# A change to a kernel

A Trainium2 kernel in raw Bass. Each change is traced through the code before it is run; then its result is given, and at the end why.

## The inputs

From the reference program:

~~~python
kernel_name = 'mk_flamingo_gated_d1_seqx_r8_68d43a'
~~~

The reference program's inputs, by name, type and shape:

~~~text
x: float32 [32, 128, 128]
ctx_1024: float32 [32, 128, 128]
g_xattn: float32 [1]
g_ffn: float32 [1]
L0_xattn_Wq: float32 [128, 128]
L0_xattn_bq: float32 [128]
L0_xattn_Wk: float32 [128, 128]
L0_xattn_bk: float32 [128]
L0_xattn_Wv: float32 [128, 128]
L0_xattn_bv: float32 [128]
L0_xattn_Wo: float32 [128, 128]
L0_xattn_bo: float32 [128]
L0_ffn_w_gate: int32 [384, 128]
L0_ffn_w_up: int32 [384, 128]
L0_ffn_w_down: int32 [128, 384]
~~~

## The kernel

This version passes the check below. Parts that the changes do not touch are left out, as marked.

~~~python
from contextlib import ExitStack
import concourse.bass as bass
from concourse import mybir
F32 = mybir.dt.float32
F32R = mybir.dt.float32r
BF16 = mybir.dt.bfloat16
I32 = mybir.dt.int32
ALU = mybir.AluOpType
ACT = mybir.ActivationFunctionType
AX = mybir.AxisListType.X
D = 128
S = 128
HD = 8
GRP = 4
HPG = 4
HEADS = GRP * HPG
ROWS = HPG * HD
NSLOT = 3
KROWS = NSLOT * ROWS
SEQ = 2
T = SEQ * S
HID_T = 3
PAIRS = HEADS // 2
VW = HD + 1
EPS = 1e-5
W_SCALE = 1.0 / 127.0
LEAD = 5
SCORE_SCALE = float(HD) ** -0.5
DMA = 16
HI = 0
LO = {"q": 2, "k": 1}
COPY = {"q": 1, "k": 2}
class Step:
    def __init__(self, i, p, blocks):
        self.i, self.p, self.blocks = i, p, blocks
        self.n = 2 * i + p
    def block(self, k):
        return 2 * self.i + (self.p + k)
    def par(self, k):
        return (self.p + k) % 2
    def half(self, k):
        return self.i + (self.p + k) // 2
    def has(self, k):
        return not isinstance(self.n, int) or 0 <= self.n + k < self.blocks
def build(nc, x, ctx_in, g_xattn, g_ffn, Wq, bq, Wk, bk, Wv, bv, Wo, bo, w_gate, w_up, w_down, out):
    NB = x.shape[0] // SEQ
    x_v = x.rearrange("(n b) t c -> n t b c", b=SEQ)
    c_v = ctx_in.rearrange("(n b) t c -> n t b c", b=SEQ)
    out_v = out.rearrange("(n b) t c -> n t b c", b=SEQ)
    with ExitStack() as stack:
        def sb(name, shape, dt=F32):
            return stack.enter_context(nc.sbuf_tensor(name, shape, dt))
        totals = {}
        def sem(name, total):
            s = stack.enter_context(nc.semaphore(name))
            totals[s] = total
            return s
        def wait(eng, s, count):
            if isinstance(count, int):
                count = min(count, totals[s])
                if count <= 0:
                    return
            eng.wait_ge(s, count)
        w_nat = sb("w_nat", [D, 4, D])
# ... lines 65 to 67 left out
        dn_nat = sb("dn_nat", [D, HID_T, D])
        wqT, wkT, wvT, woT = (sb(n, [D, D]) for n in ("wqT", "wkT", "wvT", "woT"))
        guT = sb("guT", [D, 2, HID_T, D])
        dnT = sb("dnT", [D, HID_T, D])
        ident = sb("ident", [D, D])
        ident_bf = sb("ident_bf", [D, D], BF16)
        head_sel = sb("head_sel", [D, HEADS, D], BF16)
        b_row = sb("b_row", [1, 2, D])
        b_row_p = sb("b_row_p", [1, 2, D])
        b_col = sb("b_col", [D, 2])
        b_grp = sb("b_grp", [ROWS, 2, GRP])
        one = sb("one", [1, 1])
        bv_col = sb("bv_col", [D, 1])
        bv_wide = sb("bv_wide", [D, D])
        bo_all = sb("bo_all", [D, D])
        gates = sb("gates", [D, 2])
        tanh_x = sb("tanh_x", [D, 1])
# ... lines 85 to 88 left out
        x_in = sb("x_in", [S, 2, SEQ, D])
        c_in = sb("c_in", [S, 2, SEQ, D])
        x_res = sb("x_res", [S, 2, SEQ, D])
# ... lines 92 to 97 left out
        k_new = sb("k_new", [KROWS, GRP, T], F32R)
        plain = {w: sb(f"{w}_plain", [KROWS, 2, GRP, T], F32R) for w in "qk"}
        wide = {w: sb(f"{w}_wide", [KROWS, 2, GRP, HPG, T], F32R) for w in "qk"}
# ... lines 101 to 103 left out
        neg_max_T = sb("neg_max_T", [D, SEQ, S], BF16)
        probs = sb("probs", [S, 2, HPG * S])
        o_raw = sb("o_raw", [D, 2, 2, S])
        o_inv = sb("o_inv", [S, 2, 2, GRP])
        o_tok = sb("o_tok", [S, D])
        oT = sb("oT", [D, S])
        x1 = sb("x1", [S, 2, SEQ, D])
        xn2 = sb("xn2", [S, SEQ, D])
        xn2T = sb("xn2T", [D, T])
        th = sb("th", [D, HID_T, T])
        up = sb("up", [D, HID_T, T])
# ... lines 115 to 117 left out
        def bank(name):
            return stack.enter_context(nc.psum_tensor(name, [128, 512], F32))
        ps_a = bank("ps_a")
        ps_b = bank("ps_b")
        ps_o = bank("ps_o")
        ps_t = bank("ps_t")
        ps_s = bank("ps_s")
        ps_k = bank("ps_k")
        ps_q = bank("ps_q")
        ps_m = bank("ps_m")
        ffn_bank = [ps_m, ps_k, ps_m]
        ps_s_bf = ps_s[:, :].bitcast(BF16)
        BT = NB * SEQ
        w_attn_in = sem("w_attn_in", 4 * DMA)
        w_ffn_in = sem("w_ffn_in", 3 * DMA)
        small_in = sem("small_in", 6 * DMA)
        x_loaded = [sem(f"x_loaded{i}", NB // 2 * DMA) for i in range(2)]
        c_loaded = [sem(f"c_loaded{i}", NB // 2 * DMA) for i in range(2)]
        res_loaded = [sem(f"res_loaded{i}", NB // 2 * DMA) for i in range(2)]
        WD = HPG * DMA
        k_copied = sem("k_copied", NB * DMA)
        plain_landed = {w: [sem(f"{w}_plain_landed{i}", NB // 2 * DMA) for i in range(2)] for w in "qk"}
        wide_landed = {w: [sem(f"{w}_wide_landed{i}", NB // 2 * WD) for i in range(2)] for w in "qk"}
        stored = [sem(f"stored{i}", NB // 2 * DMA) for i in range(2)]
        ident_set = sem("ident_set", 3)
        cleared = {"k": sem("k_cleared", 2), "q": sem("q_cleared", 2)}
        rows_set = sem("rows_set", 3)
        consts_set = sem("consts_set", 6)
        ffn_w_f32 = sem("ffn_w_f32", 2)
        tanh_ready = sem("tanh_ready", 2)
        attn_w_turned = sem("attn_w_turned", 1)
        attn_w_ready = sem("attn_w_ready", 6)
# ... lines 150 to 155 left out
        b_done = sem("b_done", BT * GRP)
# ... lines 157 to 167 left out
        xn2_turned = sem("xn2_turned", NB)
        max_T_ready = sem("max_T_ready", BT)
# ... lines 170 to 174 left out
        hi_ready = {w: sem(f"{w}_hi_ready", NB * GRP) for w in "qk"}
# ... lines 176 to 181 left out
        lo_ready = {w: sem(f"{w}_lo_ready", NB * GRP) for w in "qk"}
# ... lines 183 to 186 left out
        o_inv_done = sem("o_inv_done", 2 * BT)
        o_tok_ready = sem("o_tok_ready", 2 * BT)
        x1_ready = sem("x1_ready", BT)
# ... lines 190 to 193 left out
        xn2_ready = sem("xn2_ready", NB)
        res_ready = sem("res_ready", NB)
        h_ready = sem("h_ready", NB * HID_T)
        def run(eng, step, first, last, loop_first, loop_last):
            for n in range(first, loop_first):
                step(Step(n // 2, n % 2, NB))
            with eng.Fori(loop_first // 2, (loop_last + 1) // 2) as i:
                for p in range(2):
                    step(Step(i, p, NB))
            for n in range(loop_last + 1, last + 1):
                step(Step(n // 2, n % 2, NB))
        FIRST, LAST = -3, NB + 2
        LOOP_FIRST, LOOP_LAST = 6, NB - 5
        block = stack.enter_context(nc.Block())
        @block.sync
        def _(sp):
            def load_inputs(st, k):
                n, p = st.block(k), st.par(k)
                wait(sp, xn_ready, n - 1)
                sp.dma_start(x_in[:, p], x_v[n]).then_inc(x_loaded[p], DMA)
                wait(sp, xc_turned, n - 1)
                sp.dma_start(c_in[:, p], c_v[n]).then_inc(c_loaded[p], DMA)
            def load_residual(st):
                if st.has(1):
                    wait(sp, x1_ready, SEQ * st.n)
                    sp.dma_start(x_res[:, st.par(1)], x_v[st.block(1)]).then_inc(res_loaded[st.par(1)], DMA)
            def step(st):
                n, p = st.n, st.p
                if st.has(-3):
                    wait(sp, x2_ready, n - 2)
                    sp.dma_start(out_v[st.block(-3)], x2[:, st.par(-3)]).then_inc(stored[st.par(-3)], DMA)
                def widen(w, src):
                    if isinstance(n, int) and n < 0:
                        wait(sp, cleared[w], n + 3)
                    for j in range(HPG):
                        sp.dma_start(wide[w][j:KROWS:HPG, p, :, j, :].bitcast(F32),
                                     src[j:KROWS:HPG].bitcast(F32)).then_inc(wide_landed[w][p], DMA)
                def copy_slot(w, tile, landed):
                    sp.dma_start(tile[ROWS * COPY[w]:ROWS * (COPY[w] + 1)].bitcast(F32),
                                 tile[0:ROWS].bitcast(F32)).then_inc(landed, DMA)
                if st.has(2):
                    wait(sp, lo_ready["k"], GRP * (n + 3))
                    copy_slot("k", k_new, k_copied)
                    wait(sp, k_copied, DMA * (n + 3))
                    widen("k", k_new[:, :, :])
                if st.has(4):
                    load_inputs(st, 4)
                load_residual(st)
                if st.has(2):
                    wait(sp, b_done, 8 * (n + 1))
                    sp.dma_start(plain["k"][:, p].bitcast(F32), k_new[:, :, :].bitcast(F32)
                                 ).then_inc(plain_landed["k"][p], DMA)
                    wait(sp, lo_ready["q"], GRP * (n + 3))
                    copy_slot("q", plain["q"][:, p], plain_landed["q"][p])
                    wait(sp, plain_landed["q"][p], DMA * (st.half(2) + 1))
                    widen("q", plain["q"][:, p])
            load_inputs(Step(0, 0, NB), 0)
            sp.dma_start(w_nat[:, 0, :], Wq).then_inc(w_attn_in, DMA)
            sp.dma_start(w_nat[:, 1, :], Wk).then_inc(w_attn_in, DMA)
            sp.dma_start(w_nat[:, 2, :], Wv).then_inc(w_attn_in, DMA)
            sp.dma_start(w_nat[:, 3, :], Wo).then_inc(w_attn_in, DMA)
            sp.dma_start(b_row[:, 0, :], bq.unsqueeze(0)).then_inc(small_in, DMA)
            sp.dma_start(b_row[:, 1, :], bk.unsqueeze(0)).then_inc(small_in, DMA)
            sp.dma_start(bv_col[:, :], bv.unsqueeze(1)).then_inc(small_in, DMA)
            sp.dma_start(bo_all[:, :], bo.partition_broadcast(D)).then_inc(small_in, DMA)
            sp.dma_start(gates[:, 0:1], g_xattn.partition_broadcast(D)).then_inc(small_in, DMA)
            sp.dma_start(gates[:, 1:2], g_ffn.partition_broadcast(D)).then_inc(small_in, DMA)
            sp.dma_start(gu_int[:, 0], w_gate.rearrange("(t p) d -> p t d", p=D)).then_inc(w_ffn_in, DMA)
            sp.dma_start(gu_int[:, 1], w_up.rearrange("(t p) d -> p t d", p=D)).then_inc(w_ffn_in, DMA)
            sp.dma_start(dn_int[:, :, :], w_down.rearrange("p (t d) -> p t d", t=HID_T)).then_inc(w_ffn_in, DMA)
            run(sp, step, FIRST, LAST, LOOP_FIRST, LOOP_LAST)
            for p in range(2):
                sp.wait_ge(stored[p], NB // 2 * DMA)
        @block.gpsimd
        def _(pool):
            def normalise(which, src, dst, ready, n):
                wait(pool, var_ready[which], n + 1)
                pool.tensor_tensor(rstd[:, which, :], var_eps[:, which, :], neg_half[:, :],
                                   ALU.pow).then_inc(rstd_done[which], 1)
                wait(pool, rstd_done[which], n + 1)
                pool.tensor_tensor(dst[:, :, :], src,
                                   mean_var[:, which, :, 0].unsqueeze(2).to_broadcast([S, SEQ, D]),
                                   ALU.subtract).then_inc(centred[which], 1)
                wait(pool, centred[which], n + 1)
                pool.tensor_tensor(dst[:, :, :], dst[:, :, :],
                                   rstd[:, which, :].unsqueeze(2).to_broadcast([S, SEQ, D]),
                                   ALU.mult).then_inc(ready, 1)
            def step(st):
                n = st.n
                if st.has(3):
                    wait(pool, xc_turned, n + 3)
                    normalise(0, x_in[:, st.par(3)], xn, xn_ready, st.block(3))
                if st.has(0):
                    wait(pool, res_loaded[st.par(0)], DMA * (st.half(0) + 1))
                    pool.tensor_tensor(x_res[:, st.p], x_res[:, st.p],
                                       out_bias[:, :].unsqueeze(1).to_broadcast([S, SEQ, D]),
                                       ALU.add).then_inc(res_ready, 1)
                if st.has(-2):
                    for c in range(HID_T):
                        at = HID_T * (n - 2) + c
                        wait(pool, gated_done, at + 1)
                        wait(pool, down_done, n - 2)
                        pool.tensor_tensor(hT[:, c, :], gated[:, c, :], up[:, c, :], ALU.mult).then_inc(h_ready, 1)
                if st.has(-1):
                    wait(pool, xn2_turned, n - 1)
                    normalise(1, x1[:, st.par(-1)], xn2, xn2_ready, st.block(-1))
            pool.memset(ident[:, :], 0.0).then_inc(ident_set, 1)
            pool.wait_ge(ident_set, 1)
            pool.affine_select(out=ident[:, :], in_=ident[:, :], compare_op=ALU.not_equal, fill=1.0, base=0,
                               pattern=[[-1, D]], channel_multiplier=1).then_inc(ident_set, 1)
            pool.memset(neg_half[:, :], -0.5).then_inc(ident_set, 1)
            pool.wait_ge(ident_set, 3)
            pool.memset(wide["q"][:, 0].bitcast(F32), 0.0).then_inc(cleared["q"], 1)
            step(Step(-2, 1, NB))
            step(Step(-1, 0, NB))
            pool.memset(wide["q"][:, 1].bitcast(F32), 0.0).then_inc(cleared["q"], 1)
            step(Step(-1, 1, NB))
            pool.wait_ge(bias_ready, 1)
            run(pool, step, 0, LAST, LOOP_FIRST, LOOP_LAST)
        @block.vector
        def _(dve):
            def moments(which, src, m, used):
                wait(dve, used, m)
                for b in range(SEQ):
                    dve.bn_stats(stats[:, which, b, :], src[:, b, :]).then_inc(stats_done[which], 1)
                wait(dve, stats_done[which], SEQ * (m + 1))
                dve.memset(wait_word[:, :], 0.0)
                for b in range(SEQ):
                    dve.bn_aggr(mean_var[:, which, b, :], stats[:, which, b, :]).then_inc(mean_var_done[which], 1)
                wait(dve, mean_var_done[which], SEQ * (m + 1))
                dve.tensor_scalar(var_eps[:, which, :], mean_var[:, which, :, 1], EPS, None,
                                  ALU.add).then_inc(var_ready[which], 1)
            def step(st):
                n, p = st.n, st.p
                for u in range(8):
# ... lines 329 to 344 left out
                    if u == 1 and st.has(-3):
                        wait(dve, down_done, n - 2)
                        wait(dve, stored[st.par(-3)], DMA * st.half(-3))
                        dve.tensor_tensor(x2[:, st.par(-3)], ps_m[:, 0:T].rearrange("p (s d) -> p s d", s=SEQ),
                                          x1[:, st.par(-3)], ALU.add).then_inc(x2_ready, 1)
                    if g == 1 and st.has(-1):
                        wait(dve, proj_done, seq - 1)
                        wait(dve, res_ready, n)
                        wait(dve, x2_ready, n - 2)
                        dve.tensor_tensor(x1[:, st.par(-1), b, :], ps_s[:, 0:D], x_res[:, st.par(-1), b, :],
                                          ALU.add).then_inc(x1_ready, 1)
                    if g == 2 and st.has(b - 1):
# ... lines 357 to 361 left out
                        for i in range(2):
                            dve.reciprocal(o_inv[:, i], o_v[:, :, i, :, VW * i + HD]).then_inc(o_inv_done, 1)
                        wait(dve, o_inv_done, 2 * t + 2)
                        wait(dve, otok_turned, t)
                        for i in range(2):
                            dve.tensor_tensor(tok_v[:, :, :, i, :], o_v[:, :, i, :, VW * i:VW * i + HD],
                                              o_inv[:, i].unsqueeze(3).to_broadcast([S, 2, GRP, HD]),
                                              ALU.mult).then_inc(o_tok_ready, 1)
                    if split:
                        wait(dve, max_done, GRP * (nxt + 1))
                        wait(dve, max_turned, nxt)
                        dve.tensor_copy(neg_max_bf[:, 0, :], neg_max[:, ahead % 2, :]).then_inc(max_hi, 1)
                    if u in (4, 5, 6) and st.has(-2):
# ... lines 375 to 377 left out
                        dve.scalar_tensor_tensor(out=gated[:, u - 4, :], in0=th[:, u - 4, :], scalar=1.0,
                                                 in1=ffn_bank[u - 4][:, 0:T], op0=ALU.add,
                                                 op1=ALU.mult).then_inc(gated_done, 1)
                    if u == 5 and st.has(-1):
                        wait(dve, x1_ready, SEQ * n)
                        moments(1, x1[:, st.par(-1)], n - 1, xn2_ready)
                    for w, c, src, tile, at in (("k", 1, ps_k, k_new, (2, 2, 3, 3)),
                                                ("q", 0, ps_q, plain["q"][:, p], (4, 4, 7, 7))):
# ... lines 386 to 398 left out
            dve.memset(ps_o[:, :], 0.0).then_inc(consts_set, 1)
            dve.memset(v_ones[:, :, :, :, :], 1.0).then_inc(consts_set, 1)
            dve.memset(neg_max_T[:, :, :], 0.0).then_inc(consts_set, 1)
            dve.wait_ge(ident_set, 2)
            dve.tensor_copy(ident_bf[:, :], ident[:, :]).then_inc(consts_set, 1)
            dve.wait_ge(consts_set, 5)
            dve.tensor_tensor(head_sel[:, :, :], ident_bf[:, 0:HEADS].unsqueeze(2).to_broadcast([D, HEADS, D]),
                              ident_bf[:, HEADS:2 * HEADS].unsqueeze(2).to_broadcast([D, HEADS, D]),
                              ALU.add).then_inc(consts_set, 1)
            dve.wait_ge(small_in, 6 * DMA)
            for w in range(2):
                dve.tensor_copy(b_row_p[:, w, :].rearrange("p (g d j) -> p g j d", g=GRP, d=HD),
                                b_row[:, w, :].rearrange("p (g j d) -> p g j d", g=GRP, d=HD)
                                ).then_inc(rows_set, 1)
            dve.tensor_copy(bv_wide[:, :], bv_col[:, 0:1].to_broadcast([D, D])).then_inc(rows_set, 1)
            dve.memset(wide["k"][:, 0].bitcast(F32), 0.0).then_inc(cleared["k"], 1)
            dve.wait_ge(attn_w_turned, 1)
            dve.wait_ge(tanh_ready, 2)
            for w, wT in enumerate((wqT, wkT)):
                dve.tensor_copy(wT[:, :].rearrange("p (g d j) -> p g j d", g=GRP, d=HD),
                                ps_k[:, D * w:D * (w + 1)].rearrange("p (g j d) -> p g j d", g=GRP, d=HD)
                                ).then_inc(attn_w_ready, 1)
            dve.tensor_copy(wvT[:, :], ps_k[:, 2 * D:3 * D]).then_inc(attn_w_ready, 1)
            dve.tensor_scalar(woT[:, :], ps_k[:, 3 * D:4 * D], tanh_x[:, :], None, ALU.mult).then_inc(attn_w_ready, 1)
            dve.tensor_copy(b_col[:, :], ps_m[:, 0:2]).then_inc(attn_w_ready, 1)
            dve.tensor_copy(b_grp[:, :, :], ps_m[0:ROWS, 2:2 + 2 * GRP].rearrange("p (w g) -> p w g", w=2)
                            ).then_inc(attn_w_ready, 1)
            dve.wait_ge(bias_summed, 1)
            dve.scalar_tensor_tensor(out=out_bias[:, :], in0=bo_all[:, :], scalar=tanh_x[:, :], in1=ps_a[:, 0:D],
                                     op0=ALU.mult, op1=ALU.add).then_inc(bias_ready, 1)
            step(Step(-2, 1, NB))
            step(Step(-1, 0, NB))
            dve.wait_ge(ffn_w_turned, 1)
            dve.tensor_scalar(dnT[:, :, :], ps_t[:, 0:HID_T * D].rearrange("p (t d) -> p t d", t=HID_T),
                              tanh_f[:, :], 0.5, ALU.mult, ALU.mult).then_inc(dn_w_ready, 1)
            dve.memset(wide["k"][:, 1].bitcast(F32), 0.0).then_inc(cleared["k"], 1)
            run(dve, step, -1, LAST, LOOP_FIRST, LOOP_LAST)
        @block.scalar
        def _(act):
            def step(st):
                n, p = st.n, st.p
                for u in range(8):
# ... lines 441 to 465 left out
                    if g == 3 and st.has((b + 1) // SEQ):
                        wait(act, max_turned, seq + 2)
                        wait(act, b_done, GRP * seq)
                        act.copy(neg_max_T[0:2 * HEADS, 1 - b, :], ps_s_bf[0:2 * HEADS, 0:S]).then_inc(max_T_ready, 1)
# ... lines 470 to 491 left out
                    if u in (2, 3) and st.has(2):
                        wait(act, q_done, n + 3)
                        wait(act, a_done, 8 * (n + 1))
                        for gg in (0, 1) if u == 2 else (2, 3):
                            rows = slice(ROWS * gg, ROWS * (gg + 1))
                            act.activation(plain["q"][0:ROWS, p, gg, :], ps_q[rows, 0:T], ACT.Identity,
                                           bias=b_col[rows, 0:1]).then_inc(hi_ready["q"], 1)
            act.wait_ge(small_in, 6 * DMA)
            act.activation(tanh_x[:, :], gates[:, 0:1], ACT.Tanh).then_inc(tanh_ready, 1)
            act.activation(tanh_f[:, :], gates[:, 1:2], ACT.Tanh).then_inc(tanh_ready, 1)
            act.wait_ge(w_ffn_in, 3 * DMA)
            act.activation(gu_nat[:, :, :, :], gu_int[:, :, :, :], ACT.Copy, scale=W_SCALE).then_inc(ffn_w_f32, 1)
            act.activation(dn_nat[:, :, :], dn_int[:, :, :], ACT.Copy, scale=W_SCALE).then_inc(ffn_w_f32, 1)
            act.wait_ge(consts_set, 6)
            act.wait_ge(attn_w_ready, 6)
            step(Step(-2, 1, NB))
            step(Step(-1, 0, NB))
# ... lines 509 to 514 left out
        def _(pe):
            def values(n, b, g, par):
                seq = SEQ * n + b
                wait(pe, exp_done, GRP * seq + g + 1)
                if g == 0:
                    wait(pe, o_raw_ready, seq)
                    wait(pe, v_ready, n + 1)
                for jj in range(2):
                    pair = 2 * g + jj
                    r, c = pair // GRP, pair % GRP
                    mm = pe.matmul(ps_o[32 * c:32 * c + 2 * VW, r * 2 * S:(r + 1) * 2 * S],
                                   v_ones[:, par, b, 2 * pair:2 * pair + 2, :],
                                   probs[:, g % 2, jj * 2 * S:(jj + 1) * 2 * S], start=True, stop=True)
                mm.then_inc(av_done, 1)
# ... lines 529 to 541 left out
            def step(st):
                n, p = st.n, st.p
                for u in range(8):
# ... lines 545 to 550 left out
                    if st.has(0):
# ... lines 552 to 554 left out
                        wait(pe, exp_done, slot)
                        pe.matmul(ps_b[:, :], plain["k"][:, p, g, b * S:(b + 1) * S],
                                  wide["q"][:, p, g, :, b * S:(b + 1) * S],
                                  start=True, stop=False, skip_group_check=True)
                        wait(pe, max_T_ready, seq + 1)
                        for j in range(HPG):
                            mm = pe.matmul(ps_b[:, S * j:S * (j + 1)], head_sel[:, HPG * g + j, :],
                                           neg_max_T[:, b, :], start=False, stop=(j == HPG - 1),
                                           skip_group_check=True)
                        mm.then_inc(b_done, 1)
# ... lines 565 to 576 left out
                    if g == 1 and st.has(b - 1):
# ... lines 578 to 581 left out
                        for r in range(2):
                            for i in range(2):
                                mm = pe.transpose(ps_t[:, (2 * r + i) * S:(2 * r + i + 1) * S], o_raw[:, r, i, :],
                                                  ident[:, :])
                        mm.then_inc(o_turned, 1)
                    if g == 3 and st.has((b + 1) // SEQ):
                        wait(pe, max_split, seq + 2)
                        wait(pe, x1_ready, t)
                        wait(pe, max_T_ready, seq + 1)
                        pe.transpose(ps_s_bf[0:2 * HEADS, 0:S],
                                     neg_max_bf[:, :, :].rearrange("p w h -> p (w h)"),
# ... lines 593 to 596 left out
                    if u == 4 and st.has(1):
                        wait(pe, xcT_ready, n + 2)
                        wait(pe, oT_ready, SEQ * n)
                        for s in range(SEQ):
                            mm = pe.matmul(ps_t[:, D * s:D * (s + 1)], xcT[:, st.par(1), 1, S * s:S * (s + 1)],
                                           wvT[:, :], start=True, stop=True)
                        mm.then_inc(v_done, 1)
                    if g == 0 and st.has(-1):
                        wait(pe, oT_ready, seq - 1)
                        wait(pe, x1_ready, seq - 2)
                        wait(pe, max_T_ready, seq + 1)
                        pe.matmul(ps_s[:, 0:D], oT[:, :], woT[:, :], start=True, stop=True).then_inc(proj_done, 1)
                    if u == 0 and st.has(-3):
                        wait(pe, h_ready, HID_T * (n - 2))
# ... lines 611 to 651 left out
            pe.wait_ge(w_attn_in, 4 * DMA)
            for w in range(4):
                pe.transpose(ps_k[:, D * w:D * (w + 1)], w_nat[:, w, :], ident[:, :])
            pe.wait_ge(rows_set, 3)
            pe.wait_ge(consts_set, 6)
# ... lines 657 to 662 left out
            mm.then_inc(attn_w_turned, 1)
            pe.wait_ge(attn_w_ready, 6)
            pe.matmul(ps_a[:, 0:D], bv_wide[:, :], woT[:, :], start=True, stop=True).then_inc(bias_summed, 1)
            step(Step(-2, 1, NB))
            step(Step(-1, 0, NB))
            pe.wait_ge(ffn_w_f32, 2)
            for t in range(HID_T):
                for w in range(2):
                    pe.transpose((ps_b, ps_m)[w][:, D * t:D * (t + 1)], gu_nat[:, w, t, :], ident[:, :])
                mm = pe.transpose(ps_t[:, D * t:D * (t + 1)], dn_nat[:, t, :], ident[:, :])
            mm.then_inc(ffn_w_turned, 1)
            pe.wait_ge(bias_ready, 1)
            pe.wait_ge(dn_w_ready, 1)
# ... lines 676 to 678 left out
INPUTS = ["x", "ctx_1024", "g_xattn", "g_ffn", "L0_xattn_Wq", "L0_xattn_bq", "L0_xattn_Wk", "L0_xattn_bk",
          "L0_xattn_Wv", "L0_xattn_bv", "L0_xattn_Wo", "L0_xattn_bo", "L0_ffn_w_gate", "L0_ffn_w_up",
          "L0_ffn_w_down"]
def kernel(**inputs):
# ... lines 683 to 687 left out
    for name in INPUTS:
        a = np.ascontiguousarray(inputs[name])
        arrays[f"in_{name}"] = a
        args.append(nc.dram_tensor(f"in_{name}", a.shape, mybir.dt.from_np(a.dtype), kind="ExternalInput").ap())
    shape = arrays["in_x"].shape
    out = nc.dram_tensor("out_x", shape, F32, kind="ExternalOutput").ap()
# ... lines 694 to 697 left out
~~~

## The check

Each version is built for the chip and then run in the instruction-level simulator with its race detector on. The run must end, and the outputs must be finite and agree with the reference within bounds. A version can fail by a data race, a semaphore race, a deadlock, NaN or inf, wrong values, a read of memory that it has not written, or a refusal by the build. The simulator fills memory that was never written with NaN and refuses most reads of bytes that still belong to an earlier tile.

## Change 1, to the kernel above

~~~diff
--- before.py
+++ after.py
@@ -17,6 +17,7 @@
 ROWS = HPG * HD
 NSLOT = 3
 KROWS = NSLOT * ROWS
+MROWS = KROWS + 2
 SEQ = 2
 T = SEQ * S
 HID_T = 3
@@ -24,7 +25,7 @@
 VW = HD + 1
 EPS = 1e-5
 W_SCALE = 1.0 / 127.0
-LEAD = 5
+LEAD = 7
 SCORE_SCALE = float(HD) ** -0.5
 DMA = 16
 HI = 0
@@ -71,7 +72,6 @@
         dnT = sb("dnT", [D, HID_T, D])
         ident = sb("ident", [D, D])
         ident_bf = sb("ident_bf", [D, D], BF16)
-        head_sel = sb("head_sel", [D, HEADS, D], BF16)
         b_row = sb("b_row", [1, 2, D])
         b_row_p = sb("b_row_p", [1, 2, D])
         b_col = sb("b_col", [D, 2])
@@ -96,12 +96,12 @@
         xn = sb("xn", [S, SEQ, D])
         xcT = sb("xcT", [D, 2, 2, T])
         k_new = sb("k_new", [KROWS, GRP, T], F32R)
-        plain = {w: sb(f"{w}_plain", [KROWS, 2, GRP, T], F32R) for w in "qk"}
-        wide = {w: sb(f"{w}_wide", [KROWS, 2, GRP, HPG, T], F32R) for w in "qk"}
+        plain = {w: sb(f"{w}_plain", [r, 2, GRP, T], F32R) for w, r in (("q", KROWS), ("k", MROWS))}
+        wide = {w: sb(f"{w}_wide", [r, 2, GRP, HPG, T], F32R) for w, r in (("q", MROWS), ("k", KROWS))}
         v_ones = sb("v_ones", [S, 2, SEQ, HEADS, VW])
         neg_max = sb("neg_max", [S, 2, HEADS])
         neg_max_bf = sb("neg_max_bf", [S, 2, HEADS], BF16)
-        neg_max_T = sb("neg_max_T", [D, SEQ, S], BF16)
+        neg_max_T = sb("neg_max_T", [2 * HEADS, SEQ, S], F32R)
         probs = sb("probs", [S, 2, HPG * S])
         o_raw = sb("o_raw", [D, 2, 2, S])
         o_inv = sb("o_inv", [S, 2, 2, GRP])
@@ -128,9 +128,11 @@
         ffn_bank = [ps_m, ps_k, ps_m]
         ps_s_bf = ps_s[:, :].bitcast(BF16)
         BT = NB * SEQ
-        w_attn_in = sem("w_attn_in", 4 * DMA)
+        w_qk_in = sem("w_qk_in", 2 * DMA)
+        b_qk_in = sem("b_qk_in", 2 * DMA)
+        w_vo_in = sem("w_vo_in", 2 * DMA)
         w_ffn_in = sem("w_ffn_in", 3 * DMA)
-        small_in = sem("small_in", 6 * DMA)
+        small_in = sem("small_in", 4 * DMA)
         x_loaded = [sem(f"x_loaded{i}", NB // 2 * DMA) for i in range(2)]
         c_loaded = [sem(f"c_loaded{i}", NB // 2 * DMA) for i in range(2)]
         res_loaded = [sem(f"res_loaded{i}", NB // 2 * DMA) for i in range(2)]
@@ -138,15 +140,19 @@
         k_copied = sem("k_copied", NB * DMA)
         plain_landed = {w: [sem(f"{w}_plain_landed{i}", NB // 2 * DMA) for i in range(2)] for w in "qk"}
         wide_landed = {w: [sem(f"{w}_wide_landed{i}", NB // 2 * WD) for i in range(2)] for w in "qk"}
+        max_landed = [sem(f"max_landed{b}", NB * 2 * DMA) for b in range(SEQ)]
         stored = [sem(f"stored{i}", NB // 2 * DMA) for i in range(2)]
         ident_set = sem("ident_set", 3)
         cleared = {"k": sem("k_cleared", 2), "q": sem("q_cleared", 2)}
-        rows_set = sem("rows_set", 3)
-        consts_set = sem("consts_set", 6)
+        rows_set = sem("rows_set", 2)
+        bv_set = sem("bv_set", 1)
+        consts_set = sem("consts_set", 5)
         ffn_w_f32 = sem("ffn_w_f32", 2)
         tanh_ready = sem("tanh_ready", 2)
-        attn_w_turned = sem("attn_w_turned", 1)
-        attn_w_ready = sem("attn_w_ready", 6)
+        qk_w_turned = sem("qk_w_turned", 1)
+        qk_w_ready = sem("qk_w_ready", 4)
+        vo_w_turned = sem("vo_w_turned", 1)
+        vo_w_ready = sem("vo_w_ready", 2)
         bias_summed = sem("bias_summed", 1)
         bias_ready = sem("bias_ready", 1)
         ffn_w_turned = sem("ffn_w_turned", 1)
@@ -184,7 +190,7 @@
         mean_var_done = [sem("mean_var1_done", BT), sem("mean_var2_done", BT)]
         var_ready = [sem("var1_ready", NB), sem("var2_ready", NB)]
         gated_done = sem("gated_done", NB * HID_T)
-        o_inv_done = sem("o_inv_done", 2 * BT)
+        o_inv_done = sem("o_inv_done", BT)
         o_tok_ready = sem("o_tok_ready", 2 * BT)
         x1_ready = sem("x1_ready", BT)
         x2_ready = sem("x2_ready", NB)
@@ -202,7 +208,7 @@
                     step(Step(i, p, NB))
             for n in range(loop_last + 1, last + 1):
                 step(Step(n // 2, n % 2, NB))
-        FIRST, LAST = -3, NB + 2
+        LAST = NB + 2
         LOOP_FIRST, LOOP_LAST = 6, NB - 5
         block = stack.enter_context(nc.Block())
         @block.sync
@@ -213,15 +219,14 @@
                 sp.dma_start(x_in[:, p], x_v[n]).then_inc(x_loaded[p], DMA)
                 wait(sp, xc_turned, n - 1)
                 sp.dma_start(c_in[:, p], c_v[n]).then_inc(c_loaded[p], DMA)
-            def load_residual(st):
-                if st.has(1):
-                    wait(sp, x1_ready, SEQ * st.n)
-                    sp.dma_start(x_res[:, st.par(1)], x_v[st.block(1)]).then_inc(res_loaded[st.par(1)], DMA)
             def step(st):
                 n, p = st.n, st.p
                 if st.has(-3):
                     wait(sp, x2_ready, n - 2)
                     sp.dma_start(out_v[st.block(-3)], x2[:, st.par(-3)]).then_inc(stored[st.par(-3)], DMA)
+                if st.has(0):
+                    wait(sp, x1_ready, SEQ * (n - 1))
+                    sp.dma_start(x_res[:, p], x_v[st.block(0)]).then_inc(res_loaded[p], DMA)
                 def widen(w, src):
                     if isinstance(n, int) and n < 0:
                         wait(sp, cleared[w], n + 3)
@@ -236,32 +241,32 @@
                     copy_slot("k", k_new, k_copied)
                     wait(sp, k_copied, DMA * (n + 3))
                     widen("k", k_new[:, :, :])
+                    wait(sp, lo_ready["q"], GRP * (n + 3))
+                    copy_slot("q", plain["q"][:, p], plain_landed["q"][p])
                 if st.has(4):
                     load_inputs(st, 4)
-                load_residual(st)
                 if st.has(2):
                     wait(sp, b_done, 8 * (n + 1))
-                    sp.dma_start(plain["k"][:, p].bitcast(F32), k_new[:, :, :].bitcast(F32)
+                    sp.dma_start(plain["k"][0:KROWS, p].bitcast(F32), k_new[:, :, :].bitcast(F32)
                                  ).then_inc(plain_landed["k"][p], DMA)
-                    wait(sp, lo_ready["q"], GRP * (n + 3))
-                    copy_slot("q", plain["q"][:, p], plain_landed["q"][p])
                     wait(sp, plain_landed["q"][p], DMA * (st.half(2) + 1))
                     widen("q", plain["q"][:, p])
             load_inputs(Step(0, 0, NB), 0)
-            sp.dma_start(w_nat[:, 0, :], Wq).then_inc(w_attn_in, DMA)
-            sp.dma_start(w_nat[:, 1, :], Wk).then_inc(w_attn_in, DMA)
-            sp.dma_start(w_nat[:, 2, :], Wv).then_inc(w_attn_in, DMA)
-            sp.dma_start(w_nat[:, 3, :], Wo).then_inc(w_attn_in, DMA)
-            sp.dma_start(b_row[:, 0, :], bq.unsqueeze(0)).then_inc(small_in, DMA)
-            sp.dma_start(b_row[:, 1, :], bk.unsqueeze(0)).then_inc(small_in, DMA)
+            sp.dma_start(w_nat[:, 1, :], Wk).then_inc(w_qk_in, DMA)
+            sp.dma_start(b_row[:, 1, :], bk.unsqueeze(0)).then_inc(b_qk_in, DMA)
+            sp.dma_start(w_nat[:, 0, :], Wq).then_inc(w_qk_in, DMA)
+            sp.dma_start(b_row[:, 0, :], bq.unsqueeze(0)).then_inc(b_qk_in, DMA)
+            load_inputs(Step(0, 1, NB), 0)
+            sp.dma_start(w_nat[:, 2, :], Wv).then_inc(w_vo_in, DMA)
+            sp.dma_start(w_nat[:, 3, :], Wo).then_inc(w_vo_in, DMA)
+            sp.dma_start(gates[:, 0:1], g_xattn.partition_broadcast(D)).then_inc(small_in, DMA)
+            sp.dma_start(gates[:, 1:2], g_ffn.partition_broadcast(D)).then_inc(small_in, DMA)
             sp.dma_start(bv_col[:, :], bv.unsqueeze(1)).then_inc(small_in, DMA)
             sp.dma_start(bo_all[:, :], bo.partition_broadcast(D)).then_inc(small_in, DMA)
-            sp.dma_start(gates[:, 0:1], g_xattn.partition_broadcast(D)).then_inc(small_in, DMA)
-            sp.dma_start(gates[:, 1:2], g_ffn.partition_broadcast(D)).then_inc(small_in, DMA)
             sp.dma_start(gu_int[:, 0], w_gate.rearrange("(t p) d -> p t d", p=D)).then_inc(w_ffn_in, DMA)
             sp.dma_start(gu_int[:, 1], w_up.rearrange("(t p) d -> p t d", p=D)).then_inc(w_ffn_in, DMA)
             sp.dma_start(dn_int[:, :, :], w_down.rearrange("p (t d) -> p t d", t=HID_T)).then_inc(w_ffn_in, DMA)
-            run(sp, step, FIRST, LAST, LOOP_FIRST, LOOP_LAST)
+            run(sp, step, -2, LAST, LOOP_FIRST, LOOP_LAST)
             for p in range(2):
                 sp.wait_ge(stored[p], NB // 2 * DMA)
         @block.gpsimd
@@ -280,6 +285,9 @@
                                    ALU.mult).then_inc(ready, 1)
             def step(st):
                 n = st.n
+                if st.has(-2):
+                    wait(pool, xn2_turned, n - 2)
+                    normalise(1, x1[:, st.par(-2)], xn2, xn2_ready, st.block(-2))
                 if st.has(3):
                     wait(pool, xc_turned, n + 3)
                     normalise(0, x_in[:, st.par(3)], xn, xn_ready, st.block(3))
@@ -294,19 +302,18 @@
                         wait(pool, gated_done, at + 1)
                         wait(pool, down_done, n - 2)
                         pool.tensor_tensor(hT[:, c, :], gated[:, c, :], up[:, c, :], ALU.mult).then_inc(h_ready, 1)
-                if st.has(-1):
-                    wait(pool, xn2_turned, n - 1)
-                    normalise(1, x1[:, st.par(-1)], xn2, xn2_ready, st.block(-1))
             pool.memset(ident[:, :], 0.0).then_inc(ident_set, 1)
             pool.wait_ge(ident_set, 1)
             pool.affine_select(out=ident[:, :], in_=ident[:, :], compare_op=ALU.not_equal, fill=1.0, base=0,
                                pattern=[[-1, D]], channel_multiplier=1).then_inc(ident_set, 1)
             pool.memset(neg_half[:, :], -0.5).then_inc(ident_set, 1)
             pool.wait_ge(ident_set, 3)
-            pool.memset(wide["q"][:, 0].bitcast(F32), 0.0).then_inc(cleared["q"], 1)
+            pool.memset(wide["k"][:, 0].bitcast(F32), 0.0).then_inc(cleared["k"], 1)
             step(Step(-2, 1, NB))
             step(Step(-1, 0, NB))
-            pool.memset(wide["q"][:, 1].bitcast(F32), 0.0).then_inc(cleared["q"], 1)
+            pool.memset(wide["q"][0:KROWS, 0].bitcast(F32), 0.0).then_inc(cleared["q"], 1)
+            pool.memset(wide["k"][:, 1].bitcast(F32), 0.0).then_inc(cleared["k"], 1)
+            pool.memset(wide["q"][0:KROWS, 1].bitcast(F32), 0.0).then_inc(cleared["q"], 1)
             step(Step(-1, 1, NB))
             pool.wait_ge(bias_ready, 1)
             run(pool, step, 0, LAST, LOOP_FIRST, LOOP_LAST)
@@ -347,7 +354,7 @@
                         wait(dve, stored[st.par(-3)], DMA * st.half(-3))
                         dve.tensor_tensor(x2[:, st.par(-3)], ps_m[:, 0:T].rearrange("p (s d) -> p s d", s=SEQ),
                                           x1[:, st.par(-3)], ALU.add).then_inc(x2_ready, 1)
-                    if g == 1 and st.has(-1):
+                    if g == 3 and st.has(-1):
                         wait(dve, proj_done, seq - 1)
                         wait(dve, res_ready, n)
                         wait(dve, x2_ready, n - 2)
@@ -359,13 +366,13 @@
                         wait(dve, o_tok_ready, 2 * t)
                         o_v = ps_t[:, :].rearrange("p (r i c w) -> p r i c w", r=2, i=2, c=GRP)
                         tok_v = o_tok[:, :].rearrange("p (r c i d) -> p r c i d", r=2, c=GRP, i=2)
-                        for i in range(2):
-                            dve.reciprocal(o_inv[:, i], o_v[:, :, i, :, VW * i + HD]).then_inc(o_inv_done, 1)
-                        wait(dve, o_inv_done, 2 * t + 2)
+                        den = bass.AP(ps_t[:, :].tensor, HD, [ps_t[:, :].ap[0], [2 * S, 2], [S + VW, 2], [32, GRP]])
+                        dve.reciprocal(o_inv[:, :, :, :], den).then_inc(o_inv_done, 1)
+                        wait(dve, o_inv_done, t + 1)
                         wait(dve, otok_turned, t)
                         for i in range(2):
                             dve.tensor_tensor(tok_v[:, :, :, i, :], o_v[:, :, i, :, VW * i:VW * i + HD],
-                                              o_inv[:, i].unsqueeze(3).to_broadcast([S, 2, GRP, HD]),
+                                              o_inv[:, :, i, :].unsqueeze(3).to_broadcast([S, 2, GRP, HD]),
                                               ALU.mult).then_inc(o_tok_ready, 1)
                     if split:
                         wait(dve, max_done, GRP * (nxt + 1))
@@ -378,11 +385,11 @@
                         dve.scalar_tensor_tensor(out=gated[:, u - 4, :], in0=th[:, u - 4, :], scalar=1.0,
                                                  in1=ffn_bank[u - 4][:, 0:T], op0=ALU.add,
                                                  op1=ALU.mult).then_inc(gated_done, 1)
-                    if u == 5 and st.has(-1):
+                    if u == 7 and st.has(-1):
                         wait(dve, x1_ready, SEQ * n)
                         moments(1, x1[:, st.par(-1)], n - 1, xn2_ready)
                     for w, c, src, tile, at in (("k", 1, ps_k, k_new, (2, 2, 3, 3)),
-                                                ("q", 0, ps_q, plain["q"][:, p], (4, 4, 7, 7))):
+                                                ("q", 0, ps_q, plain["q"][:, p], (4, 4, 5, 5))):
                         for gg in range(GRP):
                             if at[gg] == u and st.has(2):
                                 wait(dve, hi_ready[w], GRP * (n + 3))
@@ -398,40 +405,36 @@
             dve.memset(one[:, :], 1.0).then_inc(consts_set, 1)
             dve.memset(ps_o[:, :], 0.0).then_inc(consts_set, 1)
             dve.memset(v_ones[:, :, :, :, :], 1.0).then_inc(consts_set, 1)
-            dve.memset(neg_max_T[:, :, :], 0.0).then_inc(consts_set, 1)
+            dve.memset(plain["k"][KROWS:MROWS].bitcast(F32), 1.0).then_inc(consts_set, 1)
             dve.wait_ge(ident_set, 2)
             dve.tensor_copy(ident_bf[:, :], ident[:, :]).then_inc(consts_set, 1)
-            dve.wait_ge(consts_set, 5)
-            dve.tensor_tensor(head_sel[:, :, :], ident_bf[:, 0:HEADS].unsqueeze(2).to_broadcast([D, HEADS, D]),
-                              ident_bf[:, HEADS:2 * HEADS].unsqueeze(2).to_broadcast([D, HEADS, D]),
-                              ALU.add).then_inc(consts_set, 1)
-            dve.wait_ge(small_in, 6 * DMA)
+            step(Step(-2, 1, NB))
+            dve.wait_ge(b_qk_in, 2 * DMA)
             for w in range(2):
                 dve.tensor_copy(b_row_p[:, w, :].rearrange("p (g d j) -> p g j d", g=GRP, d=HD),
                                 b_row[:, w, :].rearrange("p (g j d) -> p g j d", g=GRP, d=HD)
                                 ).then_inc(rows_set, 1)
-            dve.tensor_copy(bv_wide[:, :], bv_col[:, 0:1].to_broadcast([D, D])).then_inc(rows_set, 1)
-            dve.memset(wide["k"][:, 0].bitcast(F32), 0.0).then_inc(cleared["k"], 1)
-            dve.wait_ge(attn_w_turned, 1)
-            dve.wait_ge(tanh_ready, 2)
+            dve.wait_ge(qk_w_turned, 1)
             for w, wT in enumerate((wqT, wkT)):
                 dve.tensor_copy(wT[:, :].rearrange("p (g d j) -> p g j d", g=GRP, d=HD),
-                                ps_k[:, D * w:D * (w + 1)].rearrange("p (g j d) -> p g j d", g=GRP, d=HD)
-                                ).then_inc(attn_w_ready, 1)
-            dve.tensor_copy(wvT[:, :], ps_k[:, 2 * D:3 * D]).then_inc(attn_w_ready, 1)
-            dve.tensor_scalar(woT[:, :], ps_k[:, 3 * D:4 * D], tanh_x[:, :], None, ALU.mult).then_inc(attn_w_ready, 1)
-            dve.tensor_copy(b_col[:, :], ps_m[:, 0:2]).then_inc(attn_w_ready, 1)
+                                ps_q[:, D * w:D * (w + 1)].rearrange("p (g j d) -> p g j d", g=GRP, d=HD)
+                                ).then_inc(qk_w_ready, 1)
+            dve.tensor_copy(b_col[:, :], ps_m[:, 0:2]).then_inc(qk_w_ready, 1)
             dve.tensor_copy(b_grp[:, :, :], ps_m[0:ROWS, 2:2 + 2 * GRP].rearrange("p (w g) -> p w g", w=2)
-                            ).then_inc(attn_w_ready, 1)
+                            ).then_inc(qk_w_ready, 1)
+            step(Step(-1, 0, NB))
+            dve.wait_ge(small_in, 4 * DMA)
+            dve.tensor_copy(bv_wide[:, :], bv_col[:, 0:1].to_broadcast([D, D])).then_inc(bv_set, 1)
+            dve.wait_ge(vo_w_turned, 1)
+            dve.wait_ge(tanh_ready, 2)
+            dve.tensor_copy(wvT[:, :], ps_t[:, 0:D]).then_inc(vo_w_ready, 1)
+            dve.tensor_scalar(woT[:, :], ps_t[:, D:2 * D], tanh_x[:, :], None, ALU.mult).then_inc(vo_w_ready, 1)
             dve.wait_ge(bias_summed, 1)
             dve.scalar_tensor_tensor(out=out_bias[:, :], in0=bo_all[:, :], scalar=tanh_x[:, :], in1=ps_a[:, 0:D],
                                      op0=ALU.mult, op1=ALU.add).then_inc(bias_ready, 1)
-            step(Step(-2, 1, NB))
-            step(Step(-1, 0, NB))
             dve.wait_ge(ffn_w_turned, 1)
-            dve.tensor_scalar(dnT[:, :, :], ps_t[:, 0:HID_T * D].rearrange("p (t d) -> p t d", t=HID_T),
+            dve.tensor_scalar(dnT[:, :, :], ps_s[:, 0:HID_T * D].rearrange("p (t d) -> p t d", t=HID_T),
                               tanh_f[:, :], 0.5, ALU.mult, ALU.mult).then_inc(dn_w_ready, 1)
-            dve.memset(wide["k"][:, 1].bitcast(F32), 0.0).then_inc(cleared["k"], 1)
             run(dve, step, -1, LAST, LOOP_FIRST, LOOP_LAST)
         @block.scalar
         def _(act):
@@ -463,10 +466,17 @@
                         wait(act, o_turned, t)
                         act.copy(o_raw[:, :, :, :], ps_o[:, :].rearrange("p (r i q) -> p r i q", r=2, i=2)
                                  ).then_inc(o_raw_ready, 1)
-                    if g == 3 and st.has((b + 1) // SEQ):
+                    if g == 1 and st.has((b + 1) // SEQ):
+                        m, pp = st.block((b + 1) // SEQ), st.par((b + 1) // SEQ)
                         wait(act, max_turned, seq + 2)
-                        wait(act, b_done, GRP * seq)
-                        act.copy(neg_max_T[0:2 * HEADS, 1 - b, :], ps_s_bf[0:2 * HEADS, 0:S]).then_inc(max_T_ready, 1)
+                        wait(act, max_landed[1 - b], 2 * DMA * m)
+                        act.copy(neg_max_T[:, 1 - b, :], ps_s_bf[0:2 * HEADS, 0:S]).then_inc(max_T_ready, 1)
+                        wait(act, max_T_ready, seq + 2)
+                        for part in range(2):
+                            act.dma_start(wide["q"][KROWS + part:KROWS + part + 1, pp, :, :, (1 - b) * S:(2 - b) * S
+                                                    ].bitcast(F32),
+                                          neg_max_T[HEADS * part:HEADS * (part + 1), 1 - b, :].bitcast(F32)
+                                          ).then_inc(max_landed[1 - b], DMA)
                     if g == 3 and st.has(b - 1):
                         wait(act, otok_turned, t + 1)
                         wait(act, proj_done, t)
@@ -496,16 +506,16 @@
                             rows = slice(ROWS * gg, ROWS * (gg + 1))
                             act.activation(plain["q"][0:ROWS, p, gg, :], ps_q[rows, 0:T], ACT.Identity,
                                            bias=b_col[rows, 0:1]).then_inc(hi_ready["q"], 1)
-            act.wait_ge(small_in, 6 * DMA)
+            step(Step(-2, 1, NB))
+            act.wait_ge(consts_set, 5)
+            act.wait_ge(qk_w_ready, 4)
+            step(Step(-1, 0, NB))
+            act.wait_ge(small_in, 4 * DMA)
             act.activation(tanh_x[:, :], gates[:, 0:1], ACT.Tanh).then_inc(tanh_ready, 1)
             act.activation(tanh_f[:, :], gates[:, 1:2], ACT.Tanh).then_inc(tanh_ready, 1)
             act.wait_ge(w_ffn_in, 3 * DMA)
             act.activation(gu_nat[:, :, :, :], gu_int[:, :, :, :], ACT.Copy, scale=W_SCALE).then_inc(ffn_w_f32, 1)
             act.activation(dn_nat[:, :, :], dn_int[:, :, :], ACT.Copy, scale=W_SCALE).then_inc(ffn_w_f32, 1)
-            act.wait_ge(consts_set, 6)
-            act.wait_ge(attn_w_ready, 6)
-            step(Step(-2, 1, NB))
-            step(Step(-1, 0, NB))
             act.wait_ge(ffn_w_turned, 1)
             for w in range(2):
                 act.copy(guT[:, w, :, :], (ps_b, ps_m)[w][:, 0:HID_T * D].rearrange("p (t d) -> p t d", t=HID_T)
@@ -552,16 +562,12 @@
                         if u == 0:
                             wait(pe, plain_landed["k"][p], DMA * (st.half(0) + 1))
                             wait(pe, wide_landed["q"][p], WD * (st.half(0) + 1))
+                        if g == 0:
+                            wait(pe, max_landed[b], 2 * DMA * (n + 1))
                         wait(pe, exp_done, slot)
                         pe.matmul(ps_b[:, :], plain["k"][:, p, g, b * S:(b + 1) * S],
                                   wide["q"][:, p, g, :, b * S:(b + 1) * S],
-                                  start=True, stop=False, skip_group_check=True)
-                        wait(pe, max_T_ready, seq + 1)
-                        for j in range(HPG):
-                            mm = pe.matmul(ps_b[:, S * j:S * (j + 1)], head_sel[:, HPG * g + j, :],
-                                           neg_max_T[:, b, :], start=False, stop=(j == HPG - 1),
-                                           skip_group_check=True)
-                        mm.then_inc(b_done, 1)
+                                  start=True, stop=True).then_inc(b_done, 1)
                     if u == 0 and st.has(-1):
                         values(n - 1, 1, GRP - 1, st.par(-1))
                     elif u > 0 and st.has(0):
@@ -584,9 +590,9 @@
                                 mm = pe.transpose(ps_t[:, (2 * r + i) * S:(2 * r + i + 1) * S], o_raw[:, r, i, :],
                                                   ident[:, :])
                         mm.then_inc(o_turned, 1)
-                    if g == 3 and st.has((b + 1) // SEQ):
+                    if g == 1 and st.has((b + 1) // SEQ):
                         wait(pe, max_split, seq + 2)
-                        wait(pe, x1_ready, t)
+                        wait(pe, x1_ready, seq - 2)
                         wait(pe, max_T_ready, seq + 1)
                         pe.transpose(ps_s_bf[0:2 * HEADS, 0:S],
                                      neg_max_bf[:, :, :].rearrange("p w h -> p (w h)"),
@@ -601,10 +607,10 @@
                             mm = pe.matmul(ps_t[:, D * s:D * (s + 1)], xcT[:, st.par(1), 1, S * s:S * (s + 1)],
                                            wvT[:, :], start=True, stop=True)
                         mm.then_inc(v_done, 1)
-                    if g == 0 and st.has(-1):
+                    if g == 2 and st.has(-1):
                         wait(pe, oT_ready, seq - 1)
                         wait(pe, x1_ready, seq - 2)
-                        wait(pe, max_T_ready, seq + 1)
+                        wait(pe, max_T_ready, seq + 2)
                         pe.matmul(ps_s[:, 0:D], oT[:, :], woT[:, :], start=True, stop=True).then_inc(proj_done, 1)
                     if u == 0 and st.has(-3):
                         wait(pe, h_ready, HID_T * (n - 2))
@@ -649,27 +655,33 @@
                                               ident[:, :])
                         mm.then_inc(xc_turned, 1)
             pe.wait_ge(ident_set, 2)
-            pe.wait_ge(w_attn_in, 4 * DMA)
-            for w in range(4):
-                pe.transpose(ps_k[:, D * w:D * (w + 1)], w_nat[:, w, :], ident[:, :])
-            pe.wait_ge(rows_set, 3)
-            pe.wait_ge(consts_set, 6)
+            pe.wait_ge(w_qk_in, 2 * DMA)
+            for w in range(2):
+                pe.transpose(ps_q[:, D * w:D * (w + 1)], w_nat[:, w, :], ident[:, :])
+            pe.wait_ge(consts_set, 5)
+            pe.wait_ge(rows_set, 2)
             for w in range(2):
                 pe.matmul(ps_m[:, w:w + 1], b_row_p[0:1, w, :], one[0:1, 0:1], start=True, stop=True)
                 for g in range(GRP):
                     at = 2 + GRP * w + g
                     mm = pe.matmul(ps_m[0:ROWS, at:at + 1], b_row_p[0:1, w, ROWS * g:ROWS * (g + 1)],
                                    one[0:1, 0:1], start=True, stop=True)
-            mm.then_inc(attn_w_turned, 1)
-            pe.wait_ge(attn_w_ready, 6)
+            mm.then_inc(qk_w_turned, 1)
+            step(Step(-2, 1, NB))
+            pe.wait_ge(w_vo_in, 2 * DMA)
+            for w in range(2):
+                mm = pe.transpose(ps_t[:, D * w:D * (w + 1)], w_nat[:, 2 + w, :], ident[:, :])
+            mm.then_inc(vo_w_turned, 1)
+            pe.wait_ge(qk_w_ready, 4)
+            step(Step(-1, 0, NB))
+            pe.wait_ge(vo_w_ready, 2)
+            pe.wait_ge(bv_set, 1)
             pe.matmul(ps_a[:, 0:D], bv_wide[:, :], woT[:, :], start=True, stop=True).then_inc(bias_summed, 1)
-            step(Step(-2, 1, NB))
-            step(Step(-1, 0, NB))
             pe.wait_ge(ffn_w_f32, 2)
             for t in range(HID_T):
                 for w in range(2):
                     pe.transpose((ps_b, ps_m)[w][:, D * t:D * (t + 1)], gu_nat[:, w, t, :], ident[:, :])
-                mm = pe.transpose(ps_t[:, D * t:D * (t + 1)], dn_nat[:, t, :], ident[:, :])
+                mm = pe.transpose(ps_s[:, D * t:D * (t + 1)], dn_nat[:, t, :], ident[:, :])
             mm.then_inc(ffn_w_turned, 1)
             pe.wait_ge(bias_ready, 1)
             pe.wait_ge(dn_w_ready, 1)
~~~

### Trace

1. Hunks in order.
- Constants: `MROWS` = 98, `LEAD` 5 to 7.
- Tiles: `head_sel` goes. `plain["k"]` and `wide["q"]` get 98 rows. `neg_max_T` becomes [32, 2, 128] F32R.
- Semaphores: weight and bias semaphores are split, `max_landed[b]` is new, `o_inv_done` is halved.
- SP: residual load for block n, q slot copy earlier, block 1 loaded ahead, `run` from -2.
- Pool: second normalise moves to step start on block n-2; clears reordered.
- DVE: x1 at g 3, one reciprocal with a hand-built AP, moments(1) at u 7, q low part at u 5, new prologue.
- ACT: max copy at g 1 plus two DMAs; prologue reordered.
- PE: one 98-row B matmul, max transpose at g 1, projection at g 2; early weights in `ps_q`, `ps_t`, `ps_s`.

2. Is the new contraction fully written? The ones are `dve.memset(plain["k"][KROWS:MROWS]...)`, starting at partition 96, covering both slots. It is among five increments of `consts_set` (one, ps_o, v_ones, ones rows, ident_bf), and PE waits for 5. The plain-k DMA writes only 0:96. `wide["q"]` rows 96 and 97 are not cleared, but each ACT DMA writes all GRP and HPG for one 128-column half, and b=0,1 cover T=256. Head order is g*4+j, as `HPG * g + j` was. Source rows 0:16 are the high parts and 16:32 the low parts. 1·hi + 1·lo replaces the selector sum, and bf16 values survive F32R. Every row has a writer.

3. Does B wait for those rows? Block 0, b=0: ACT step n=-1, b=1 has m=0, copies index 0 and issues two DMAs, giving `max_landed[0]` = 32. PE at n=0, u=0 waits `2*DMA*(0+1)` = 32. For b=1, ACT at n=0, u=1 supplies 32 before PE u=4. In the middle, n=6 waits 224, exactly seven pairs. For the last block the count is NB*32, the total. ACT waits `2*DMA*m` before the next pair, so increments of different blocks cannot mix. The two DMAs of a pair share a semaphore, but only the full sum is waited for, as the Trainium skill's DMA page requires.

4. Can the DMA overwrite a row still in use? At step n, b=1 it writes block n+1, whose slot held block n-1. At b=0 it writes block n, whose slot held n-2. ACT has already processed the exps of those older slots, and each needs its `b_done`. The exp lines are left out, but `exp_done` gates later B's in slot order. On the source side, `wait(act, max_landed[1-b], 2*DMA*m)` precedes the copy and `wait(act, max_T_ready, seq+2)` precedes the DMA. Closed as far as printed.

5. `ps_s`: PE g 1 transposes index seq+1 after `x1_ready, seq-2`. The previous projection, at seq-1, made index seq-3, so count seq-2 covers its read. PE g 2 projects seq-2 after `max_T_ready, seq+2`, so the copy of seq+1 is finished. DVE reads at g 3. Counts past BT are clamped in the tail. No bank overlap.

6. `LEAD`: with 7, the last head group of seq+1 (slot 4·seq+7) is reduced by DVE at g=0 instead of g=2, two slots earlier, just as the transpose moved from g 3 to g 1. A of block n+1 starts at u=0 of step n. It needs plain q and wide k from SP step n-1; both are now issued before `wait(sp, b_done, 8*(n+1))`, so B of step n-1 does not stand between them in a cycle. q low at u 5 follows ACT hi at u 2,3. The exact split condition is left out.

7. Residual and second normalise. SP step n loads block n into `x_res[p]` after x1 count 2(n-1), which covers block n-2. Pool adds it in step n, DVE consumes it in step n+1. Pool step n normalises block n-2 after `var_ready` n-1, which DVE made at u 7 of step n-1. `moments(1)` at step n waits `xn2_ready` n-1, which Pool gives at the start of step n. The x1 slot is rewritten only after x2 of its old block. No cycle.

8. Reciprocal AP: offset 8, strides 256, 137, 32. The old view had r 256, i 128 plus 9, c 32. Equal, and the output order (r,i,c) matches `o_inv[:, :, i, :]`. The count t+1 matches BT.

9. Prologue. DVE runs step -3, then makes the bias rows; PE waits `rows_set` 2 before its own step -3. Would DVE step -3 wait on PE? If it evacuated the xc transposes there would be a hang, but those lines are left out. ACT runs its step -3 unguarded, which suits it as the evacuator. PE step -3 runs before `qk_w_ready`, with weights in `ps_q` and biases in `ps_m`; the bank of the xc transposes is likewise left out. PE's step -2 waits `qk_w_ready` 4 (2+1+1). `ps_t` gets Wv and Wo, and its first printed use is v at n=-1, after `bias_ready`. `ps_s` gets the down weights, whose read precedes `dn_w_ready`. `ps_m` is reused after `qk_w_ready`.

10. Clears: SP at n=-2 needs k count 1 (first Pool op) and q count 1 (after Pool step -2). At n=-1 it needs 2 of each, set before Pool step -1. Pool step -2 needs block 1, now loaded before `run`, and `xc_turned` 1 from PE step -3. No cycle shows.

11. Legality: the ACT DMA pairs a [1,4,4,128] destination with a [16,128] source, 2048 elements each. Dim 0 alone carries partitions on both sides. Whether the builder wants equal shapes is not known. Space shrinks by about 3.5 KiB. The matmul contracts 98 rows from partition 0 on both operands, 512 columns, one bank.

12. No printed line gives a fault. The riskiest new access is the row DMA into `wide["q"]`, closed for its reader by `wait(pe, max_landed[b], 2 * DMA * (n + 1))`. What remains is the unseen prologue order and the DMA shape. A pass is the forecast.

Verdict before the run: it passes the check (chance of passing: 76 in 100).

### Result

The version passed the check.

## Why change 1 passed

A near version failed with a data race:

~~~text
RaceCondition: Single-core race (core 0)
WRITE(x_in) without proper synchronization with prior op WRITE(x_in) that updates x_loaded1 to 16, but this WRITE only waited on x_loaded1 >= 0. Both are SDMA packets (numbered per (queue, engine) ring, over the whole run, in the order their producers registered them): prior is packets on HWDGE queue of SP (qSPDynamicHW) engines 0,1,2,3,4,5,6,7,8,9,10,11,12,13,14,15 (#6 on engine 0); current is packets on HWDGE queue of SP (qSPDynamicHW) engines 0,1,2,3,4,5,6,7,8,9,10,11,12,13,14,15 (#17 on engine 0): same ring (engine 0), but no packet from #6 up to (not including) #17 carries DMB or WB, and  [cut]
[cut]
~~~

From that version to this one:

~~~diff
--- before.py
+++ after.py
@@ -209,5 +209,5 @@
             for n in range(loop_last + 1, last + 1):
                 step(Step(n // 2, n % 2, NB))
-        FIRST, LAST = -3, NB + 2
+        LAST = NB + 2
         LOOP_FIRST, LOOP_LAST = 6, NB - 5
         block = stack.enter_context(nc.Block())
@@ -267,5 +267,5 @@
             sp.dma_start(gu_int[:, 1], w_up.rearrange("(t p) d -> p t d", p=D)).then_inc(w_ffn_in, DMA)
             sp.dma_start(dn_int[:, :, :], w_down.rearrange("p (t d) -> p t d", t=HID_T)).then_inc(w_ffn_in, DMA)
-            run(sp, step, FIRST, LAST, LOOP_FIRST, LOOP_LAST)
+            run(sp, step, -2, LAST, LOOP_FIRST, LOOP_LAST)
             for p in range(2):
                 sp.wait_ge(stored[p], NB // 2 * DMA)
@@ -312,7 +312,7 @@
             step(Step(-2, 1, NB))
             step(Step(-1, 0, NB))
-            pool.memset(wide["q"][:, 0].bitcast(F32), 0.0).then_inc(cleared["q"], 1)
+            pool.memset(wide["q"][0:KROWS, 0].bitcast(F32), 0.0).then_inc(cleared["q"], 1)
             pool.memset(wide["k"][:, 1].bitcast(F32), 0.0).then_inc(cleared["k"], 1)
-            pool.memset(wide["q"][:, 1].bitcast(F32), 0.0).then_inc(cleared["q"], 1)
+            pool.memset(wide["q"][0:KROWS, 1].bitcast(F32), 0.0).then_inc(cleared["q"], 1)
             step(Step(-1, 1, NB))
             pool.wait_ge(bias_ready, 1)
~~~

The easiest place to break was the early load of block 1. SP now issues `load_inputs(Step(0, 1, NB), 0)` in the prologue. The call `if st.has(4): load_inputs(st, 4)` at n = -3 would load block 1 again. `run(sp, step, -2, ...)` drops that step, so the loop's first load is block 2. Nothing else is lost: in SP's step only `has(4)` holds at n = -3.

The near version still ran from `FIRST` = -3. For block 1, `wait(sp, xn_ready, n - 1)` has count 0 and is skipped, so two DMAs wrote `x_in[:, 1]` with no wait between them. The printed DMA order matches the message. Counting from 0, the first block-1 load is #6. After c_in, Wv, Wo, two gates, bv, bo, two gu_int and dn_int, the repeat is #17. The message states the rule: no proper synchronization between the two writes. The Trainium skill's DMA page agrees that sharing a queue orders no completion.

The third hunk guards another place. A clear of all 98 rows of `wide["q"]` slot 0, after Pool's n = -2 step, has no printed order against ACT's DMA into rows 96 and 97 at n = -1. A race there is likely, not run. Clearing `0:KROWS` keeps the writes disjoint.

On a chip. No chip run of this version is shown, and a pass in the simulator leaves that open.

The trace in hindsight. The forecast was right. Steps 2 to 5 decided it, by following the writers and waits of rows 96 and 97 and the use of `ps_s`. Step 10 noted block 1 "now loaded before `run`" but never asked whether the loop loads it again; step 1 had only listed "`run` from -2". Step 2 saw that the two rows are "not cleared" without saying why that matters.

False in step 10: k count 1 is the "first Pool op". Two memsets and an `affine_select` precede that clear, so it is the fourth.

Steps 4, 6 and 9, and the `xc_turned` claim in step 10, rest partly on left-out lines. The pass settles for the checker the prologue order in step 9 and the DMA shapes in step 11.

To carry over. When a load is hoisted from a software-pipelined loop into the prologue, evaluate the loop's first steps by hand and check that each block is loaded once. When rows with their own writer are added to a tile, check that older whole-tile clears leave them out.
